# A change to a kernel

A Trainium2 kernel in raw Bass. Each change is traced through the code before it is run; then its result is given, and at the end why.

## The inputs

From the reference program:

~~~python
kernel_name = 'mk_perceiver_d2_seqx_r4_9baca3'
~~~

The reference program's inputs, by name, type and shape:

~~~text
x: float32 [1, 128, 256]
ctx_1024: float32 [1, 12544, 256]
mask_BxSxS2_bf1: bool [1, 128, 12544]
L0_xattn_Wq: float32 [256, 256]
L0_xattn_Wkv: float32 [256, 512]
L0_xattn_Wo: float32 [256, 256]
L0_attn_Wq: float32 [256, 768]
L0_attn_Wk: float32 [256, 768]
L0_attn_Wv: float32 [256, 1536]
L0_attn_Wg: float32 [256, 1536]
L0_attn_Wo: float32 [1536, 256]
L0_attn_conv_q: float32 [768, 4]
L0_attn_conv_k: float32 [768, 4]
L0_attn_conv_v: float32 [1536, 4]
L0_attn_Wgk: float32 [256, 12]
L0_attn_Wb: float32 [256, 12]
L0_attn_b_b: float32 [12]
L0_attn_A_log: float32 [12]
L0_attn_dt_bias: float32 [12]
L0_attn_g_norm_weight: float32 [128]
L0_ffn_router_w: float32 [8, 256]
L0_ffn_router_b: float32 [8]
L0_ffn_expert_w: float32 [8, 256, 256]
L0_ffn_expert_b: float32 [8, 256]
L1_xattn_Wq: float32 [256, 256]
L1_xattn_bq: float32 [256]
L1_xattn_Wk: float32 [256, 256]
L1_xattn_bk: float32 [256]
L1_xattn_Wv: float32 [256, 256]
L1_xattn_bv: float32 [256]
L1_attn_Wqkv: float32 [768, 256]
L1_attn_Wout: float32 [256, 256]
L1_attn_Wgate: float32 [256, 256]
L1_attn_bgate: float32 [256]
L1_attn_decay_param: float32 [16]
L1_ffn_Wg: float32 [256, 8]
L1_ffn_bg: float32 [8]
L1_ffn_We: float32 [8, 256, 256]
L1_ffn_be: float32 [8, 256]
~~~

## The kernel

This version passes the check below. Parts that the changes do not touch are left out, as marked.

~~~python
from contextlib import ExitStack
import concourse.bass as bass
from concourse import mybir
F32 = mybir.dt.float32
BF16 = mybir.dt.bfloat16
U8 = mybir.dt.uint8
ALU = mybir.AluOpType
ACT = mybir.ActivationFunctionType
AX = mybir.AxisListType
P = 128
D = 256
DC = D // P
M = 12544
CT = 7
# ... lines 15 to 19 left out
LOWEST = -float(2.0 ** 101)
H0, D0 = 4, 64
S0 = D0 ** -0.5
H1, D1 = 16, 16
S1 = D1 ** -0.5
K_TERM = (0, 1, 0, 1, 2, 0)
Q_TERM = (0, 0, 1, 1, 0, 2)
NJ = len(K_TERM)
KROWS = NJ * D1
KONES = KROWS + 3
# ... lines 30 to 37 left out
E = 8
HL, DL = 16, 16
def build(nc, a, out):
# ... lines 41 to 43 left out
    def S(name):
        if name not in sems:
            sems[name] = nc.alloc_semaphore(name)
        return sems[name]
    def renew(keep):
        old = [sems.pop(name) for name in list(sems) if name not in keep]
        counts.clear()
        nc.clear_and_free_semaphores(old)
        with nc.Block() as block:
            @block.gpsimd
            def _(pool):
                pool.nop()
    def some(value):
        return not (isinstance(value, int) and value <= 0)
    def nth(name):
        counts[name] = counts.get(name, 0) + 1
        return counts[name]
# ... lines 61 to 64 left out
    def sb(st, name, shape, dt=F32):
        return st.enter_context(nc.sbuf_tensor(name, shape, dt))
    def running_maximum(dve, x, c, s, mx, top, run, reads, steps):
        dve.wait_ge(S("smread" + x), reads * (c + 1))
        dve.tensor_reduce(top[:], mx[:], AX.X, ALU.max).then_inc(S("maxstep" + x), 1)
        dve.wait_ge(S("maxstep" + x), steps * c + 1)
        dve.tensor_tensor(run[:, s], run[:, 1 - s], top[:], ALU.max).then_inc(S("maxstep" + x), 1)
        dve.wait_ge(S("maxstep" + x), steps * c + 2)
    with ctx:
        bank = [ctx.enter_context(nc.psum_tensor(f"bank{i}", [P, 512], F32)) for i in range(8)]
        bankb = [b[:].bitcast(BF16) for b in bank]
        keep = ctx.enter_context(ExitStack())
        xres = sb(keep, "xres", [P, D])
        ident = sb(keep, "ident", [P, P])
        identb = sb(keep, "identb", [P, P], BF16)
        onesb = sb(keep, "onesb", [P, P], BF16)
# ... lines 81 to 88 left out
        hT = sb(keep, "hT", [P, DC, P])
        def ln_dve(dve, tag):
            dve.bn_stats(stats[:], xres[:]).then_inc(S(tag + "_stats"), 1)
            dve.wait_ge(S(tag + "_stats"), nth(tag + "_stats"))
            dve.bn_aggr(mv[:], stats[:]).then_inc(S(tag + "_var"), 1)
            dve.wait_ge(S(tag + "_var"), nth(tag + "_var"))
            dve.wait_ge(S(tag + "_rstd"), 2)
            dve.tensor_scalar(xn[:], xres[:], mv[:, 0:1], rstd[:, 0:1], ALU.subtract, ALU.mult).then_inc(S(tag + "_xn"), 1)
            dve.wait_ge(S(tag + "_xn"), nth(tag + "_xn"))
        def ln_pool(pool, tag):
            pool.wait_ge(S(tag + "_var"), 1)
            pool.tensor_scalar(rstd[:], mv[:, 1:2], LN_EPS, None, ALU.add).then_inc(S(tag + "_rstd"), 1)
            pool.wait_ge(S(tag + "_rstd"), nth(tag + "_rstd"))
            pool.tensor_tensor(rstd[:], rstd[:], mhalf[:, 0:1], ALU.pow).then_inc(S(tag + "_rstd"), 1)
            pool.wait_ge(S(tag + "_rstd"), nth(tag + "_rstd"))
        def ln_pe(pe, tag, b):
            pe.wait_ge(S(tag + "_xn"), 1)
            for k in range(DC):
                ins = pe.transpose(bank[b][:, k * P:(k + 1) * P], xn[:, k * P:(k + 1) * P], ident[:])
            ins.then_inc(S(tag + "_xnT"), 1)
        def ln_act(act, tag, b):
# ... lines 110 to 117 stand in the diff
        Wo = sb(gw, "Wo", [P, NH, D])
        Wgb = sb(gw, "Wgb", [P, DC, 2 * NH])
# ... lines 120 to 123 left out
        def load_delta_weights(eng):
            def get(dst, src):
                eng.dma_start(dst, src).then_inc(S("gw_in"), 16)
# ... lines 127 to 135 left out
            get(convw[:, 2 * KB:], wcols(a["L0_attn_conv_v"], VB))
            get(gbias[:, 0:NH], a["L0_attn_dt_bias"].partition_broadcast(P))
# ... lines 138 to 144 stand in the diff
        xa = ExitStack()
        Wo0 = sb(xa, "Wo0", [P, DC, D])
# ... lines 147 to 174 left out
        def chunk_of(c):
            return ctx_rows[bass.ds(c * CH, CH), :].rearrange("(t p) d -> p t d", p=P)
        with nc.Block() as block:
            @block.sync
            def _(sp):
                sp.dma_start(xres[:], a["x"].rearrange("b q d -> (b q) d")).then_inc(S("x_in"), 16)
                sp.dma_start(Wq0[:], wcols(a["L0_xattn_Wq"])).then_inc(S("wq0_in"), 16)
                sp.dma_start(Wkv0[:], wcols(a["L0_xattn_Wkv"])).then_inc(S("wkv0_in"), 16)
                sp.dma_start(Wo0[:], wcols(a["L0_xattn_Wo"])).then_inc(S("wo0_in"), 16)
            @block.gpsimd
            def _(pool):
# ... lines 186 to 188 left out
                pool.memset(ident[:], 0.0).then_inc(S("ident"), 1)
                pool.wait_ge(S("ident"), nth("ident"))
                pool.affine_select(out=ident[:], in_=ident[:], compare_op=ALU.not_equal, fill=1.0, base=0,
                                              pattern=[[-1, P]], channel_multiplier=1).then_inc(S("ident"), 1)
                pool.wait_ge(S("ident"), nth("ident"))
                ln_pool(pool, "ln0")
                pool.tensor_copy(identb[:], ident[:]).then_inc(S("identb"), 1)
                pool.wait_ge(S("identb"), nth("identb"))
                pool.memset(onesb[:], 1.0).then_inc(S("onesb"), 1)
                pool.wait_ge(S("onesb"), nth("onesb"))
# ... lines 199 to 209 left out
                pool.memset(run0[:], LOWEST).then_inc(S("run0_lowest"), 1)
            @block.vector
            def _(dve):
                dve.memset(q0[:], 0.0).then_inc(S("q0_zero"), 1)
                dve.wait_ge(S("x_in"), 16)
                ln_dve(dve, "ln0")
                dve.wait_ge(S("q0_zero"), 1)
                dve.wait_ge(S("q0_psum"), 1)
                for b in range(DC):
                    for e in range(2):
                        r = slice(e * D0, (e + 1) * D0)
                        dve.tensor_scalar(q0[r, b, e, :], bank[1][r, b * P:(b + 1) * P], S0, None,
                                          ALU.mult).then_inc(S("q0"), 1)
            @block.tensor
            def _(pe):
                pe.wait_ge(S("ident"), 2)
                ln_pe(pe, "ln0", 0)
                pe.wait_ge(S("ln0_hT"), 1)
                pe.wait_ge(S("wq0_in"), 16)
                for b in range(DC):
                    for k in range(DC):
                        ins = pe.matmul(bank[1][:, b * P:(b + 1) * P], Wq0[:, k, b * P:(b + 1) * P], hT[:, k, :],
                                        start=(k == 0), stop=(k == DC - 1))
                ins.then_inc(S("q0_psum"), 1)
            @block.scalar
            def _(act):
                ln_act(act, "ln0", 0)
# ... lines 237 to 249 left out
        with nc.Block() as block:
            @block.sync
            def _(sp):
                def load(c, s):
                    if some(4 * (c - 1)):
                        sp.wait_ge(S("xp0"), 4 * (c - 1))
                    sp.dma_start(ctx0[:, s], chunk_of(c)).then_inc(S(f"ctx0_{s}"), 16)
                    if some(c - 1):
                        sp.wait_ge(S("pen0"), c - 1)
                    sp.dma_start(mask0[:, s], mask_rows[:, bass.ds(c * CH, CH)]).then_inc(S(f"mask0_{s}"), 16)
                load(0, 0)
                load(1, 1)
                def step(c, s, n):
                    load(c + 2, s)
                step(0, 0, 0)
                with sp.Fori(0, (NCH - 4) // 2) as i:
                    step(i * 2 + 1, 1, i)
                    step(i * 2 + 2, 0, i + 1)
                step(NCH - 3, 1, None)
            @block.tensor
            def _(pe):
# ... lines 271 to 358 left out
            def _(dve):
# ... lines 360 to 423 left out
                def last(c, s, n):
# ... lines 425 to 430 left out
            def _(act):
# ... lines 432 to 513 left out
        with nc.Block() as block:
            @block.gpsimd
            def _(pool):
# ... lines 517 to 574 left out
            def _(dve):
# ... lines 576 to 607 left out
                dve.tensor_tensor(gp[:], gp[:], ge[:, 0:NH], ALU.add).then_inc(S("gstep"), 1)
# ... lines 609 to 640 left out
                for g in range(NG):
# ... lines 642 to 644 left out
                    dve.tensor_tensor(X[:, hb(g)], bc(ident[:], 1, [P, GH, P]), X[:, hb(g)], ALU.subtract).then_inc(S("XU"), 1)
# ... lines 646 to 651 left out
                for g in range(NG):
# ... lines 653 to 655 left out
                    dve.tensor_tensor(U[:, hb(g)], bc(ident[:], 1, [P, GH, P]), U[:, hb(g)], ALU.subtract).then_inc(S("XU"), 1)
# ... lines 657 to 661 left out
                for n in range(1, len(LEVELS) - 1):
                    for g in range(NG):
                        dve.wait_ge(S("XZ"), NG * (n - 1) + g + 1)
                        dve.tensor_tensor(X[:, hb(g)], X[:, hb(g)], b4(3 + g), ALU.subtract).then_inc(S("X"), 1)
                        dve.wait_ge(S("ZU"), NG * (n - 1) + g + 1)
                        dve.tensor_tensor(U[:, hb(g)], U[:, hb(g)], b4(g), ALU.subtract).then_inc(S("U"), 1)
                for g in range(NG):
                    dve.wait_ge(S("dmm"), g + 1)
                    dve.wait_ge(S("w"), g + 1)
                    dve.tensor_tensor(dl[:, hb(g)], w[:, hb(g)], b4(g), ALU.subtract).then_inc(S("dl"), 1)
# ... lines 672 to 679 left out
                    dve.tensor_tensor(oh[:, hb(g)], oh[:, hb(g)], bc(ss[:, hb(g)], 2, [P, GH, DV]), ALU.mult).then_inc(S("on"), 1)
                dve.wait_ge(S("x2_psum"), 1)
                dve.tensor_tensor(xres[:], xres[:], bank[6][:, 0:D], ALU.add).then_inc(S("x2"), 1)
                dve.wait_ge(S("x2"), nth("x2"))
            @block.scalar
# ... lines 685 to 690 stand in the diff
                act.wait_ge(S("ge_in"), 1)
                act.activation(ge[:], ge[:], ACT.Exp).then_inc(S("ge"), 1)
# ... lines 693 to 722 left out
                for g in range(NG):
                    act.wait_ge(S("AT_psum"), g + 1)
                    act.copy(AT[:, hb(g)], b4((3, 4, 3)[g])).then_inc(S("AT"), 1)
                for n in range(1, len(LEVELS) - 1):
                    for g in range(NG):
                        act.wait_ge(S("Zmm"), NG * (n - 1) + g + 1)
                        act.copy(Z[:, hb(g)], b4(g)).then_inc(S("Z"), 1)
                for g in range(NG):
                    act.wait_ge(S("wmm"), g + 1)
                    act.copy(w[:, hb(g)], b4(3 + g)).then_inc(S("w"), 1)
                for g in range(NG):
                    act.wait_ge(S("zmm"), g + 1)
                    act.copy(Z[:, hb(g)], b4(g)).then_inc(S("z"), 1)
# ... lines 736 to 742 left out
                for g in range(NG):
                    act.wait_ge(S("oT_psum"), g + 1)
                    act.copy(oT[:, hb(g)], b4(g)).then_inc(S("oT"), 1)
            @block.tensor
            def _(pe):
# ... lines 748 to 755 left out
                for k in range(DC):
                    ins = pe.transpose(bank[7][:, k * P:(k + 1) * P], o0[:, k * P:(k + 1) * P], ident[:])
                ins.then_inc(S("o0T_psum"), 1)
                pe.wait_ge(S("o0T"), 1)
                pe.wait_ge(S("wo0_in"), 16)
# ... lines 761 to 766 stand in the diff
                for k in range(DC):
# ... lines 768 to 773 stand in the diff
                            ins = pe.matmul(bank[g][:, j * P:(j + 1) * P], Wc[:, k, b * P:(b + 1) * P], hT[:, k, :],
                                            start=(k == 0), stop=(k == DC - 1))
                    ins.then_inc(S("cproj"), 1)
                for g, b in enumerate((6, 0, 1)):
# ... lines 778 to 854 left out
                ins.then_inc(S("x2_psum"), 1)
# ... lines 856 to 862 stand in the diff
            rw = sb(mo, "rw" + tag, [E, D])
            rb = sb(mo, "rb" + tag, [P, E])
            eb = sb(mo, "eb" + tag, [E, D])
            order = sb(mo, "order" + tag, [P, E])
            lg = sb(mo, "lg" + tag, [P, E])
            lx = sb(mo, "lx" + tag, [P, E])
# ... lines 869 to 877 left out
            def product(pe, g):
                pe.wait_ge(S(n("eT")), 2 * g + 2)
# ... lines 880 to 884 left out
            with nc.Block() as block:
                @block.sync
                def _(sp):
                    if router_rows:
                        sp.dma_start(rw[:], router).then_inc(S(n("rw_in")), 16)
                    else:
# ... lines 891 to 896 stand in the diff
                        sp.wait_ge(S("out"), 16)
                @block.gpsimd
                def _(pool):
# ... lines 900 to 907 stand in the diff
                        for k in range(DC):
                            ins = pe.transpose(bank[1][:, k * E:(k + 1) * E], rw[:, k * P:(k + 1) * P], ident[0:E, 0:E])
                        ins.then_inc(S(n("rwT_psum")), 1)
                        pe.wait_ge(S(n("rwT")), 1)
                    pe.wait_ge(S(n("ln_hT")), 1)
# ... lines 913 to 929 stand in the diff
                    pe.transpose(bank[1][0:E, 0:P], wt[:], ident[:]).then_inc(S(n("wtT_psum")), 1)
                    pe.wait_ge(S(n("wtT")), 1)
                    pe.wait_ge(S(n("eb_in")), 16)
# ... lines 933 to 946 stand in the diff
                    act.wait_ge(S(n("wtT_psum")), 1)
                    act.copy(wtT[:], bank[1][0:E, 0:P]).then_inc(S(n("wtT")), 1)
                @block.vector
                def _(dve):
                    ln_dve(dve, n("ln"))
                    dve.wait_ge(S(n("rb_in")), 16)
                    dve.wait_ge(S(n("logits_psum")), 1)
                    dve.tensor_tensor(lg[:], bank[2][:, 0:E], rb[:], ALU.add).then_inc(S(n("step")), 1)
# ... lines 955 to 957 left out
                    dve.tensor_scalar(lx[:], lg[:], best[:, 0:1], None, ALU.subtract).then_inc(S(n("shifted")), 1)
                    dve.wait_ge(S(n("shifted")), nth(n("shifted")))
                    dve.wait_ge(S(n("order")), E)
                    for r in range(top):
                        if r:
                            dve.scalar_tensor_tensor(out=lg[:], in0=pick[:], scalar=LOWEST, in1=lg[:], op0=ALU.mult,
                                                         op1=ALU.add).then_inc(S(n("step")), 1)
# ... lines 965 to 975 left out
                        if r:
                            dve.tensor_tensor(chosen[:], chosen[:], pick[:], ALU.add).then_inc(S(n("step")), 1)
# ... lines 978 to 984 left out
                    dve.tensor_reduce(total[:], ex[:] if top == 1 else wt[:], AX.X, ALU.add).then_inc(S(n("step")), 1)
# ... lines 986 to 990 left out
                    for e in range(E):
                        dve.wait_ge(S(n("y")), e // 2 + 1)
                        dve.scalar_tensor_tensor(out=xres[:], in0=bank[(5, 6, 7, 0)[e // 2]][:, (e % 2) * D:(e % 2 + 1) * D],
                                                     scalar=wt[:, e:e + 1], in1=xres[:], op0=ALU.mult, op1=ALU.add).then_inc(S(n("step")), 1)
                        dve.wait_ge(S(n("step")), nth(n("step")))
                    dve.wait_ge(S(n("bias_psum")), 1)
# ... lines 997 to 1007 stand in the diff
        acc1 = sb(xb, "acc1", [P, H1, D1 + 1])
        bv1 = sb(xb, "bv1", [P, D])
        rd1 = sb(xb, "rd1", [P, H1])
        o1 = sb(xb, "o1", [P, D])
        l1 = ExitStack()
        VW = H1 * (D1 + 1) + D1 - 1
# ... lines 1014 to 1020 stand in the diff
        kf = sb(l1, "kf", [P, 2, HCH])
        kt3 = sb(l1, "kt3", [P, 3, DC, CH], BF16)
        mx1 = sb(l1, "mx1", [P, H1, 2])
        top1 = sb(l1, "top1", [P, H1])
        run1 = sb(l1, "run1", [P, 2, H1])
        dm1 = sb(l1, "dm1", [P, 2, H1])
        f1 = sb(l1, "f1", [P, 2, H1])
        HP = 32
        neg1 = sb(l1, "neg1", [P, H1])
        n31 = sb(l1, "n31", [P, 3, HP], BF16)
        n3T1 = sb(l1, "n3T1", [3 * HP, 2, P], BF16)
        p1 = sb(l1, "p1", [P, 4, GH * P])
        ots1 = sb(l1, "ots1", [P, GH * P])
# ... lines 1034 to 1104 stand in the diff
            (("T0",), ("V0",)), (("T1",), ()), (("T2",), ("V1",)), (("T3",), ()), (("S0",), ("S1",)),
            (("S2", "K0", "S3"), ("S4",)), (("S5",), ("S6",)), (("S7",), ("S8",)), (("S9", "K1", "S10"), ("S11",)),
# ... lines 1107 to 1109 left out
            ((), ()), ((), ()), ((), ()))
        def early(op):
# ... lines 1112 to 1118 stand in the diff
                last_kv = [done for done in PRO1 if done[0][0] in "KV"][-1:]
                PRO1.append((op[:-1], int(op[-1]), last_kv[0][:2] if last_kv else None))
        def steps1(eng, step):
            step(0, 0, 0, True, True)
            with eng.Fori(0, (NCH - 4) // 2) as i:
# ... lines 1124 to 1135 left out
        def parts(eng, c, k):
            half, b = k // 2, k % 2
            cols = slice(half * HCH, (half + 1) * HCH)
            eng.wait_ge(S("kread1"), 4 * c + k + 1)
            eng.tensor_tensor(kt3[:, 1, b, cols], kf[:, k % 2, :], kt3[:, 0, b, cols], ALU.subtract).then_inc(S("k21"), 1)
            eng.wait_ge(S("k21"), 4 * c + k + 1)
            eng.tensor_tensor(kf[:, k % 2, :], kf[:, k % 2, :], kt3[:, 0, b, cols], ALU.subtract).then_inc(S("kr1"), 1)
            eng.wait_ge(S("kr1"), 4 * c + k + 1)
            eng.tensor_tensor(kt3[:, 2, b, cols], kf[:, k % 2, :], kt3[:, 1, b, cols], ALU.subtract).then_inc(S("k31"), 1)
        with nc.Block() as block:
            @block.sync
            def _(sp):
                def load(c, s):
                    if some(4 * (c - 1)):
                        sp.wait_ge(S("xp1"), 4 * (c - 1))
                    sp.dma_start(ctx1[:, s], chunk_of(c)).then_inc(S(f"ctx1_{s}"), 16)
# ... lines 1152 to 1167 left out
                def rows(c, s):
                    sp.wait_ge(S("n3T1"), c + 1)
                    for k in range(3):
                        sp.dma_start(qrows[KROWS + k:KROWS + k + 1, s],
                                     n3T1[k * HP:k * HP + H1, s, :]).then_inc(S(f"mrow1_{s}"), 16)
                sp.wait_ge(S("q3"), 3)
                sp.dma_start(qscr.rearrange("k (b p) q -> p (k b) q", b=DC),
                             q3[:].rearrange("p k b q -> p (k b) q")).then_inc(S("qscr"), 16)
                sp.wait_ge(S("qscr"), 16)
                for s in range(2):
                    for j in range(NJ):
                        sp.dma_start(qrows[j * D1:(j + 1) * D1, s],
                                     qscr[Q_TERM[j]].rearrange("(h d) q -> d h q", d=D1)).then_inc(S("qrows_in"), 16)
                store(0, 0, 0)
                gather(0, 0, 0)
                load(2, 0)
# ... lines 1184 to 1190 stand in the diff
                def step(c, s, n, two, one):
                    if one and not (isinstance(c, int) and c == 0):
                        gather(c + 1, 1 - s, n + s)
                    if two and not (isinstance(c, int) and c == NCH - 3):
# ... lines 1195 to 1197 left out
                    if one:
                        rows(c + 1, 1 - s)
# ... lines 1200 to 1205 stand in the diff
            @block.tensor
            def _(pe):
                def bank_free(last_kv):
                    if last_kv:
                        op, c = last_kv
                        pe.wait_ge(S("kread1" if op[0] == "K" else "vread1"), 4 * c + int(op[1:]) + 1)
                def side(op, c, s, n, last_kv=None):
# ... lines 1213 to 1219 left out
                    if op[0] == "T":
                        if k == 0:
                            pe.wait_ge(S(f"ctx1_{s}"), 16 * n + 16)
# ... lines 1223 to 1231 left out
                    elif op[0] == "K":
# ... lines 1233 to 1235 left out
                        for i in range(DC):
                            ins = pe.matmul(bank[KV1][:, 0:HCH], WT1[:, 1, i, b * P:(b + 1) * P],
# ... lines 1238 to 1240 left out
                    elif op[0] == "S":
                        h, half = k // 2, k % 2
                        if k == 0:
                            pe.wait_ge(S(f"krows_{s}"), 16 * NJ * (n + 1))
                            if isinstance(c, int) and c == 0:
                                pe.wait_ge(S("qrows_in"), 16 * 2 * NJ)
                                pe.wait_ge(S("krows_ones"), 16)
                        if k == 2:
                            pe.wait_ge(S("ctxT1"), min(4 * (c + 2), 4 * NCH) if isinstance(c, int) else 4 * (c + 2))
                        elif some(2 * H1 * c + max(k - 2, 0)):
                            pe.wait_ge(S("smread1"), 2 * H1 * c + max(k - 2, 0))
                        pe.matmul(bank[SM1[k % 3]][:, 0:HCH], qrows[0:KROWS, s, h, :],
                                  krows[0:KROWS, s, h, half * HCH:(half + 1) * HCH],
                                  start=True, stop=True).then_inc(S("sm1"), 1)
                    elif op[0] == "V":
                        t0, nt = VG[k]
                        bank_free(last_kv)
                        for t in range(nt):
                            for i in range(DC):
                                ins = pe.matmul(bank[KV1][:, t * D:(t + 1) * D],
# ... lines 1261 to 1266 stand in the diff
                        pe.transpose(bankb[XP1][0:3 * HP, 0:P], n31[:].rearrange("p k h -> p (k h)"),
                                     identb[:]).then_inc(S("mt1"), 1)
                def scores(c, s, n, u):
# ... lines 1270 to 1272 left out
                    if some(UNITS * c + u - 1):
# ... lines 1274 to 1294 left out
                def turn(c):
                    pe.wait_ge(S("ots1"), c + 1)
                    pe.wait_ge(S("acc1"), 2 * c + 1)
# ... lines 1298 to 1313 left out
                turn(NCH - 1)
            @block.vector
# ... lines 1316 to 1322 stand in the diff
                        dve.wait_ge(S("sm1"), 2 * H1 * c + k + 1)
                        dve.tensor_reduce(mx1[:, h, half:half + 1], bank[SM1[k % 3]][:, 0:HCH], AX.X,
                                          ALU.max).then_inc(S("smread1"), 1)
                    elif op[0] == "M":
                        running_maximum(dve, "1", c, s, mx1, top1, run1, 2 * H1, 6)
                        dve.tensor_scalar(neg1[:], run1[:, s], -1.0, None, ALU.mult).then_inc(S("maxstep1"), 1)
                        if some(c):
                            dve.wait_ge(S("mt1"), c)
                        dve.tensor_scalar(n31[:, 0, 0:H1], run1[:, s], -1.0, None, ALU.mult).then_inc(S("maxstep1"), 1)
                        if some(c - 1):
                            dve.wait_ge(S("f1"), c - 1)
                        dve.tensor_tensor(dm1[:, s], run1[:, 1 - s], run1[:, s], ALU.subtract).then_inc(S("dm1"), 1)
                        dve.wait_ge(S("maxstep1"), 6 * c + 4)
                        dve.tensor_tensor(neg1[:], neg1[:], n31[:, 0, 0:H1], ALU.subtract).then_inc(S("maxstep1"), 1)
                        dve.wait_ge(S("maxstep1"), 6 * c + 5)
                        dve.tensor_copy(n31[:, 1, 0:H1], neg1[:]).then_inc(S("maxstep1"), 1)
                        dve.wait_ge(S("maxstep1"), 6 * c + 6)
                        dve.tensor_tensor(n31[:, 2, 0:H1], neg1[:], n31[:, 1, 0:H1], ALU.subtract).then_inc(S("n31"), 1)
                def rescale(c, s):
                    dve.wait_ge(S("acc1"), 2 * c + 1)
                    dve.wait_ge(S("f1"), c + 1)
                    dve.tensor_tensor(acc1[:], acc1[:], bc(f1[:, s, :], 2, [P, H1, D1 + 1]), ALU.mult).then_inc(S("acc1"), 1)
                    dve.wait_ge(S("acc1"), 2 * c + 2)
                    dve.wait_ge(S("ob1"), c + 1)
# ... lines 1347 to 1352 stand in the diff
                    if not (isinstance(c, int) and c == 0):
# ... lines 1354 to 1358 left out
            def _(act):
                def side(op, c, s, n):
                    k = int(op[1:])
                    if op[0] == "T":
# ... lines 1363 to 1366 left out
                        act.copy(ctxT1[:, s, h, t0 * P:(t0 + nt) * P], bank[XP1][:, 0:nt * P]).then_inc(S("ctxT1"), 1)
                    elif op[0] == "K":
# ... lines 1369 to 1376 left out
                        act.activation(kt3[:, 0, b, cols], bank[KV1][:, 0:HCH], ACT.Identity,
                                       bias=b1[:, 1, b:b + 1]).then_inc(S("kread1"), 1)
                    elif op[0] == "V":
                        t0, nt = VG[k]
                        act.wait_ge(S("vmm1"), 4 * c + k + 1)
                        if some(UNITS * (c - 1)):
                            act.wait_ge(S("pv1"), UNITS * (c - 1))
# ... lines 1384 to 1389 stand in the diff
                        act.wait_ge(S("dm1"), c + 1)
                        act.activation(f1[:, s, :], dm1[:, s, :], ACT.Exp).then_inc(S("f1"), 1)
                def softmax(c, s, u):
                    act.wait_ge(S("st1"), UNITS * c + u + 1)
                    if some(UNITS * c + u - 3):
                        act.wait_ge(S("pv1"), UNITS * c + u - 3)
                    act.activation(p1[:, u % 4, :], bank[ST1[u % 2]][:], ACT.Exp).then_inc(S("exp1"), 1)
                def read_out(c):
                    act.wait_ge(S("pv1"), UNITS * (c + 1))
                    act.wait_ge(S("acc1"), 2 * c + 1)
                    act.copy(ots1[:], bank[OT1][:]).then_inc(S("ots1"), 1)
                for op, c, _ in PRO1:
                    side(op, c, c, 0)
                def step(c, s, n, two, one):
                    if not (isinstance(c, int) and c == 0):
# ... lines 1405 to 1426 left out
        with nc.Block() as block:
            @block.sync
            def _(sp):
                dp = a["L1_attn_decay_param"].rearrange("(c h) -> c h", c=DC)
                for c in range(DC):
                    sp.dma_start(dec[:, c:c + 1], dp[c].unsqueeze(1).to_broadcast([HL // DC, DL]).unsqueeze(2)
                                 ).then_inc(S("dec_in"), 16)
                sp.dma_start(bg[:], a["L1_attn_bgate"].rearrange("(c p) -> p c", c=DC),
                             allow_slow_non_contiguous=True).then_inc(S("bg_in"), 16)
            @block.gpsimd
            def _(pool):
                pool.memset(blk16[:], 1.0).then_inc(S("blk16"), 1)
                pool.wait_ge(S("blk16"), nth("blk16"))
                v = blk16[:].rearrange("p (b u) -> p b u", u=DL)
                pool.affine_select(out=v, in_=v, compare_op=ALU.is_ge, fill=0.0, base=0,
                                              pattern=[[-DL, P // DL], [0, DL]], channel_multiplier=1).then_inc(S("blk16"), 1)
                pool.wait_ge(S("blk16"), nth("blk16"))
                pool.affine_select(out=v, in_=v, compare_op=ALU.is_ge, fill=0.0, base=DL - 1,
                                              pattern=[[DL, P // DL], [0, DL]], channel_multiplier=-1).then_inc(S("blk16"), 1)
                pool.wait_ge(S("blk16"), nth("blk16"))
                ln_pool(pool, "ln3")
            @block.vector
            def _(dve):
                dve.reciprocal(rd1[:], acc1[:, :, D1]).then_inc(S("lstep"), 1)
                dve.wait_ge(S("lstep"), nth("lstep"))
                o3 = o1[:].rearrange("p (h d) -> p h d", h=H1)
                dve.tensor_tensor(o3, acc1[:, :, 0:D1], bc(rd1[:], 2, [P, H1, D1]), ALU.mult).then_inc(S("lstep"), 1)
                dve.wait_ge(S("lstep"), nth("lstep"))
                dve.wait_ge(S("bv1_in"), 16)
                dve.tensor_tensor(o1[:], o1[:], bv1[:], ALU.add).then_inc(S("lstep"), 1)
                dve.wait_ge(S("lstep"), nth("lstep"))
                dve.tensor_tensor(xres[:], xres[:], o1[:], ALU.add).then_inc(S("lstep"), 1)
# ... lines 1459 to 1461 left out
                dve.tensor_scalar(dec[:], dec[:], 1.0, None, ALU.add).then_inc(S("lstep"), 1)
# ... lines 1463 to 1476 left out
                dve.wait_ge(S("eng"), 1)
                dve.tensor_tensor(q4, q4, ng[:], ALU.add).then_inc(S("lstep"), 1)
# ... lines 1479 to 1481 left out
                for c in range(DC):
                    d = dec[:, c:c + 1].to_broadcast([P, P])
                    dve.tensor_tensor_scan(scan[:, 2 + c], d, qkv[:, 2 + c], 0.0, ALU.mult, ALU.add).then_inc(S("lstep"), 1)
# ... lines 1485 to 1500 left out
                dve.tensor_tensor(kvp[:], ol[:], qkv[:, 4:6], ALU.subtract).then_inc(S("lstep"), 1)
                dve.wait_ge(S("lstep"), nth("lstep"))
                dve.wait_ge(S("egate"), DC)
                dve.tensor_scalar(gl[:], gl[:], 1.0, None, ALU.add).then_inc(S("lstep"), 1)
# ... lines 1505 to 1509 left out
                dve.tensor_tensor(kvp[:], kvp[:], qkv[:, 4:6], ALU.add).then_inc(S("mixed"), 1)
                dve.wait_ge(S("mixed"), nth("mixed"))
                dve.wait_ge(S("x5_psum"), 1)
                dve.tensor_tensor(xres[:], xres[:], bank[6][:, 0:D], ALU.add).then_inc(S("x5"), 1)
                dve.wait_ge(S("x5"), nth("x5"))
            @block.scalar
            def _(act):
                act.wait_ge(S("dec_in"), 16 * DC)
                act.activation(dec[:], dec[:], ACT.Exp, scale=-1.0).then_inc(S("edec"), 1)
                for i in range(5):
                    act.wait_ge(S("lT_psum"), i + 1)
                    act.copy(lT[:, :, 2 * i:2 * i + 2, :], bank[1 + i % 2][:].rearrange("p (k c o) -> p k c o", k=DC, c=2)
                             ).then_inc(S("lT"), 1)
                ln_act(act, "ln3", 0)
                act.wait_ge(S("qkv_psum"), 1)
                act.copy(qkv[:, 0:4], b4(3)).then_inc(S("qkv"), 1)
                act.wait_ge(S("qkv_psum"), 2)
                act.copy(qkv[:, 4:6], bank[4][:, 0:D].rearrange("p (c t) -> p c t", c=2)).then_inc(S("qkv"), 1)
                act.wait_ge(S("ng"), 1)
                act.activation(ng[:], ng[:], ACT.Exp).then_inc(S("eng"), 1)
                act.wait_ge(S("gate_psum"), 1)
                act.wait_ge(S("nbg"), 1)
                for c in range(DC):
                    act.activation(gl[:, c], bank[5][:, c * P:(c + 1) * P], ACT.Exp, scale=-1.0,
                                   bias=bg[:, c:c + 1]).then_inc(S("egate"), 1)
            @block.tensor
            def _(pe):
# ... lines 1537 to 1569 left out
                                    start=(k == 0), stop=(k == DC - 1))
                ins.then_inc(S("x5_psum"), 1)
# ... lines 1572 to 1579 stand in the diff
    from concourse import mybir as _mybir
    from concourse.bass_utils import run_bass_kernel_spmd as _run
# ... lines 1582 to 1593 left out
~~~

## The check

Each version is built for the chip and then run in the instruction-level simulator with its race detector on. The run must end, and the outputs must be finite and agree with the reference within bounds. A version can fail by a data race, a semaphore race, a deadlock, NaN or inf, wrong values, a read of memory that it has not written, or a refusal by the build. The simulator fills memory that was never written with NaN and refuses most reads of bytes that still belong to an earlier tile.

## Change 1, to the kernel above

~~~diff
--- before.py
+++ after.py
@@ -110,8 +110,8 @@
             act.wait_ge(S(tag + "_xnT"), 1)
             act.copy(hT[:].rearrange("p k t -> p (k t)"), bank[b][:, 0:D]).then_inc(S(tag + "_hT"), 1)
         raw1 = sb(keep, "raw1", [P, 3, DC, D])
-        er = ExitStack()
-        ew0 = sb(er, "ew0", [P, E * DC, D])
+        WT1 = sb(keep, "WT1", [P, 3, DC, D])
+        ew = sb(keep, "ew", [P, E * DC, D])
         gw = ExitStack()
         Wc = sb(gw, "Wc", [P, DC, CB * P])
         Wg = sb(gw, "Wg", [P, DC, NH * DV])
@@ -138,7 +138,7 @@
             get(gbias[:, NH:], a["L0_attn_b_b"].partition_broadcast(P))
             get(nA[:], a["L0_attn_A_log"].partition_broadcast(P))
             get(gnw[:], a["L0_attn_g_norm_weight"].partition_broadcast(P))
-            eng.dma_start(ew0[:], a["L0_ffn_expert_w"].rearrange("e (c p) d -> p (e c) d", p=P)).then_inc(S("ew0_in"), 16)
+            eng.dma_start(ew[:], a["L0_ffn_expert_w"].rearrange("e (c p) d -> p (e c) d", p=P)).then_inc(S("ew0_in"), 16)
             for k, name in enumerate(("L1_xattn_Wq", "L1_xattn_Wk", "L1_xattn_Wv")):
                 eng.dma_start(raw1[:, k], wcols(a[name])).then_inc(S("raw1_in"), 16)
         GW_LOADS = 14
@@ -685,6 +685,9 @@
             def _(act):
                 act.wait_ge(S("o0T_psum"), 1)
                 act.copy(oT0[:].rearrange("p k t -> p (k t)"), bank[7][:, 0:D]).then_inc(S("o0T"), 1)
+                for w_ in range(3):
+                    act.wait_ge(S("WT1_psum"), w_ + 1)
+                    act.copy(WT1[:, w_].rearrange("p k o -> p (k o)"), bank[3 + w_][:]).then_inc(S("WT1"), 1)
                 ln_act(act, "ln1", 7)
                 act.wait_ge(S("gw_in"), 16 * GW_LOADS)
                 act.activation(nA[:], nA[:], ACT.Exp).then_inc(S("nA"), 1)
@@ -761,6 +764,13 @@
                 for k in range(DC):
                     ins = pe.matmul(bank[6][:, 0:D], oT0[:, k, :], Wo0[:, k, :], start=(k == 0), stop=(k == DC - 1))
                 ins.then_inc(S("x1_psum"), 1)
+                pe.wait_ge(S("raw1_in"), 48)
+                for w_ in range(3):
+                    for k in range(DC):
+                        for c in range(DC):
+                            ins = pe.transpose(bank[3 + w_][:, (k * DC + c) * P:(k * DC + c + 1) * P],
+                                               raw1[:, w_, c, k * P:(k + 1) * P], ident[:])
+                    ins.then_inc(S("WT1_psum"), 1)
                 ln_pe(pe, "ln1", 7)
                 pe.wait_ge(S("ln1_hT"), 1)
                 pe.wait_ge(S("gw_in"), 16 * GW_LOADS)
@@ -768,6 +778,8 @@
                     ins = pe.matmul(bank[7][:, 0:2 * NH], hT[:, k, :], Wgb[:, k, :], start=(k == 0), stop=(k == DC - 1))
                 ins.then_inc(S("gates_psum"), 1)
                 for g in range(CB // GH):
+                    if g >= 3:
+                        pe.wait_ge(S("WT1"), g - 2)
                     for j in range(GH):
                         b = g * GH + j
                         for k in range(DC):
@@ -856,7 +868,7 @@
         gd.close()
         xa.close()
         gw.close()
-        def experts(tag, ew, router, router_rows, router_bias, expert_bias, top, last):
+        def experts(tag, router, router_rows, router_bias, expert_bias, top, last, loads=None, clears=None):
             mo = ExitStack()
             eT = sb(mo, "eT" + tag, [P, DC, E, D])
             rwT = sb(mo, "rwT" + tag, [P, DC, E])
@@ -891,6 +903,8 @@
                         sp.dma_start(rwT[:], wcols(router)).then_inc(S(n("rw_in")), 16)
                     sp.dma_start(rb[:], router_bias.partition_broadcast(P)).then_inc(S(n("rb_in")), 16)
                     sp.dma_start(eb[:], expert_bias).then_inc(S(n("eb_in")), 16)
+                    if loads:
+                        loads(sp)
                     if last:
                         sp.wait_ge(S(n("x")), 1)
                         sp.dma_start(out.rearrange("b q d -> (b q) d"), xres[:]).then_inc(S("out"), 16)
@@ -900,8 +914,21 @@
                     for e in range(E):
                         pool.memset(order[:, e:e + 1], float(E - e)).then_inc(S(n("order")), 1)
                     ln_pool(pool, n("ln"))
+                    if clears:
+                        clears(pool)
                 @block.tensor
                 def _(pe):
+                    def expert(i):
+                        if i >= 2:
+                            pe.wait_ge(S(n("eT")), i - 1)
+                        for k in range(DC):
+                            for c in range(DC):
+                                ins = pe.transpose(bank[3 + i % 2][:, (k * DC + c) * P:(k * DC + c + 1) * P],
+                                                   ew[:, i * DC + c, k * P:(k + 1) * P], ident[:])
+                        ins.then_inc(S(n("eT_psum")), 1)
+                    pe.wait_ge(S(tag + "ew_in" if last else "ew0_in"), 16)
+                    expert(0)
+                    expert(1)
                     ln_pe(pe, n("ln"), 0)
                     pe.wait_ge(S(n("rw_in")), 16)
                     if router_rows:
@@ -913,17 +940,9 @@
                     for k in range(DC):
                         ins = pe.matmul(bank[2][:, 0:E], hT[:, k, :], rwT[:, k, :], start=(k == 0), stop=(k == DC - 1))
                     ins.then_inc(S(n("logits_psum")), 1)
-                    pe.wait_ge(S(tag + "ew_in" if last else "ew0_in"), 16)
-                    for i in range(E):
-                        if i >= 2:
-                            if some(i - 1):
-                                pe.wait_ge(S(n("eT")), i - 1)
-                        for k in range(DC):
-                            for c in range(DC):
-                                ins = pe.transpose(bank[3 + i % 2][:, (k * DC + c) * P:(k * DC + c + 1) * P],
-                                                   ew[:, i * DC + c, k * P:(k + 1) * P], ident[:])
-                        ins.then_inc(S(n("eT_psum")), 1)
-                        if i >= 2 and i % 2:
+                    for i in range(2, E):
+                        expert(i)
+                        if i % 2:
                             product(pe, i // 2 - 1)
                     product(pe, E // 2 - 1)
                     pe.wait_ge(S(n("wt")), 1)
@@ -933,14 +952,18 @@
                     pe.matmul(bank[2][:, 0:D], wtT[:], eb[:], start=True, stop=True).then_inc(S(n("bias_psum")), 1)
                 @block.scalar
                 def _(act):
+                    def expert(i):
+                        act.wait_ge(S(n("eT_psum")), i + 1)
+                        act.copy(eT[:, :, i, :], bank[3 + i % 2][:].rearrange("p (k o) -> p k o", k=DC)
+                                 ).then_inc(S(n("eT")), 1)
+                    expert(0)
+                    expert(1)
                     if router_rows:
                         act.wait_ge(S(n("rwT_psum")), 1)
                         act.copy(rwT[:].rearrange("p k e -> p (k e)"), bank[1][:, 0:DC * E]).then_inc(S(n("rwT")), 1)
                     ln_act(act, n("ln"), 0)
-                    for i in range(E):
-                        act.wait_ge(S(n("eT_psum")), i + 1)
-                        act.copy(eT[:, :, i, :], bank[3 + i % 2][:].rearrange("p (k o) -> p k o", k=DC)
-                                 ).then_inc(S(n("eT")), 1)
+                    for i in range(2, E):
+                        expert(i)
                         if i == 2:
                             act.wait_ge(S(n("shifted")), 1)
                             act.activation(ex[:], lx[:], ACT.Exp).then_inc(S(n("ex")), 1)
@@ -997,11 +1020,6 @@
                     dve.tensor_tensor(xres[:], xres[:], bank[2][:, 0:D], ALU.add).then_inc(S(n("x")), 1)
                     dve.wait_ge(S(n("x")), nth(n("x")))
             mo.close()
-        renew(("ew0_in", "raw1_in"))
-        experts("moe0", ew0, a["L0_ffn_router_w"], True, a["L0_ffn_router_b"], a["L0_ffn_expert_b"], 1, False)
-        er.close()
-        fw = ExitStack()
-        ew1 = sb(fw, "ew1", [P, E * DC, D])
         lw = ExitStack()
         lraw = sb(lw, "lraw", [P, 10, D])
         xb = ExitStack()
@@ -1014,7 +1032,6 @@
         qrows = sb(l1, "qrows", [KONES, 2, H1, P], BF16)
         krows = sb(l1, "krows", [KONES, 2, H1, CH], BF16)
         v1 = sb(l1, "v1", [P, 2, CT, VW])
-        WT1 = sb(l1, "WT1", [P, 3, DC, D])
         b1 = sb(l1, "b1", [P, 2, DC])
         ctx1 = sb(l1, "ctx1", [P, 2, CT, D])
         ctxT1 = sb(l1, "ctxT1", [P, 2, DC, CH])
@@ -1034,71 +1051,28 @@
         kscr = nc.dram_tensor("kscr", (2, 3, D, CH), BF16).ap()
         qscr = nc.dram_tensor("qscr", (3, D, P), BF16).ap()
         q3 = sb(l1, "q3", [P, 3, DC, P], BF16)
-        raw = ExitStack()
-        qf = sb(raw, "qf", [P, DC, P])
-        with nc.Block() as block:
-            @block.sync
-            def _(sp):
-                for c in range(2):
-                    sp.dma_start(ctx1[:, c], chunk_of(c)).then_inc(S(f"ctx1_{c}"), 16)
-                for k, name in enumerate(("L1_xattn_bq", "L1_xattn_bk")):
-                    sp.dma_start(b1[:, k, :], a[name].rearrange("(c p) -> p c", c=DC),
-                                 allow_slow_non_contiguous=True).then_inc(S("b1_in"), 16)
-                sp.dma_start(bv1[:], a["L1_xattn_bv"].partition_broadcast(P)).then_inc(S("bv1_in"), 16)
-                sp.dma_start(krows[KROWS:KONES].rearrange("p s h (r c) -> p (s h r) c", c=P),
-                             onesb[KROWS:KONES].unsqueeze(1).to_broadcast([3, 2 * H1 * CT, P])
-                             ).then_inc(S("krows_ones"), 16)
-            @block.gpsimd
-            def _(pool):
-                ln_pool(pool, "ln2")
-                v = v1[:].rearrange("p s t w -> p (s t) w")
-                pool.memset(v[:, :, 0:H1 * (D1 + 1)].rearrange("p t (h d) -> p t h d", h=H1)[:, :, :, D1],
-                            1.0).then_inc(S("v1_ones"), 1)
-                pool.memset(v[:, :, H1 * (D1 + 1):], 0.0).then_inc(S("v1_ones"), 1)
-                pool.memset(n31[:], 0.0).then_inc(S("n31_zero"), 1)
-                pool.memset(acc1[:], 0.0).then_inc(S("acc1"), 1)
-                pool.memset(run1[:], LOWEST).then_inc(S("run1_lowest"), 1)
-            @block.tensor
-            def _(pe):
-                ln_pe(pe, "ln2", 0)
-                pe.wait_ge(S("raw1_in"), 48)
-                for w_ in range(3):
-                    for k in range(DC):
-                        for c in range(DC):
-                            ins = pe.transpose(bank[1 + w_][:, (k * DC + c) * P:(k * DC + c + 1) * P],
-                                               raw1[:, w_, c, k * P:(k + 1) * P], ident[:])
-                    ins.then_inc(S("WT1_psum"), 1)
-                pe.wait_ge(S("WT1"), 1)
-                pe.wait_ge(S("ln2_hT"), 1)
-                for b in range(DC):
-                    for k in range(DC):
-                        ins = pe.matmul(bank[4][:, b * P:(b + 1) * P], WT1[:, 0, k, b * P:(b + 1) * P], hT[:, k, :],
-                                        start=(k == 0), stop=(k == DC - 1))
-                ins.then_inc(S("q1_psum"), 1)
-            @block.scalar
-            def _(act):
-                ln_act(act, "ln2", 0)
-                for w_ in range(3):
-                    act.wait_ge(S("WT1_psum"), w_ + 1)
-                    act.copy(WT1[:, w_].rearrange("p k o -> p (k o)"), bank[1 + w_][:]).then_inc(S("WT1"), 1)
-            @block.vector
-            def _(dve):
-                ln_dve(dve, "ln2")
-                dve.wait_ge(S("b1_in"), 32)
-                dve.wait_ge(S("q1_psum"), 1)
-                for b in range(DC):
-                    dve.tensor_scalar(qf[:, b], bank[4][:, b * P:(b + 1) * P], b1[:, 0, b:b + 1], S1,
-                                                ALU.add, ALU.mult).then_inc(S("qf"), 1)
-                    dve.wait_ge(S("qf"), nth("qf"))
-                dve.tensor_copy(q3[:, 0], qf[:]).then_inc(S("q3"), 1)
-                dve.wait_ge(S("q3"), nth("q3"))
-                dve.tensor_tensor(qf[:], qf[:], q3[:, 0], ALU.subtract).then_inc(S("qf"), 1)
-                dve.wait_ge(S("qf"), nth("qf"))
-                dve.tensor_copy(q3[:, 1], qf[:]).then_inc(S("q3"), 1)
-                dve.wait_ge(S("q3"), nth("q3"))
-                dve.tensor_tensor(q3[:, 2], qf[:], q3[:, 1], ALU.subtract).then_inc(S("q3"), 1)
-                dve.wait_ge(S("q3"), nth("q3"))
-        raw.close()
+        qf = sb(l1, "qf", [P, DC, P])
+        def l1_loads(sp):
+            for c in range(2):
+                sp.dma_start(ctx1[:, c], chunk_of(c)).then_inc(S(f"ctx1_{c}"), 16)
+            for k, name in enumerate(("L1_xattn_bq", "L1_xattn_bk")):
+                sp.dma_start(b1[:, k, :], a[name].rearrange("(c p) -> p c", c=DC),
+                             allow_slow_non_contiguous=True).then_inc(S("b1_in"), 16)
+            sp.dma_start(bv1[:], a["L1_xattn_bv"].partition_broadcast(P)).then_inc(S("bv1_in"), 16)
+            sp.dma_start(krows[KROWS:KONES].rearrange("p s h (r c) -> p (s h r) c", c=P),
+                         onesb[KROWS:KONES].unsqueeze(1).to_broadcast([3, 2 * H1 * CT, P])
+                         ).then_inc(S("krows_ones"), 16)
+        def l1_clears(pool):
+            v = v1[:].rearrange("p s t w -> p (s t) w")
+            pool.memset(v[:, :, 0:H1 * (D1 + 1)].rearrange("p t (h d) -> p t h d", h=H1)[:, :, :, D1],
+                        1.0).then_inc(S("v1_ones"), 1)
+            pool.memset(v[:, :, H1 * (D1 + 1):], 0.0).then_inc(S("v1_ones"), 1)
+            pool.memset(n31[:], 0.0).then_inc(S("n31_zero"), 1)
+            pool.memset(acc1[:], 0.0).then_inc(S("acc1"), 1)
+            pool.memset(run1[:], LOWEST).then_inc(S("run1_lowest"), 1)
+        renew(("ew0_in",))
+        experts("moe0", a["L0_ffn_router_w"], True, a["L0_ffn_router_b"], a["L0_ffn_expert_b"], 1, False,
+                l1_loads, l1_clears)
         XP1, KV1, SM1, ST1, OT1, OB1 = 0, 1, (2, 3, 0), (4, 5), 6, 7
         UNITS = CT * H1 // GH
         PLAN1 = (
@@ -1112,7 +1086,7 @@
             return op[0] in "TK"
         ALL1 = tuple(op for before, after in PLAN1 for op in before + after)
         PRO1 = []
-        for ops in ("T00 T10 K00 T20 K10 T30 K20 T01 K30 T11 V00 T21 V10 T31 V20 V30 K01",
+        for ops in ("T00 T10 K00 L00 T20 K10 Q00 T30 K20 T01 K30 T11 V00 T21 V10 T31 V20 V30 K01",
                     *(" ".join(f"S{8 * j + i}0" for i in range(8)) + (f" K{j + 1}1" if j < 3 else "") for j in range(4)),
                     "M00"):
             for op in ops.split():
@@ -1184,7 +1158,7 @@
                 store(1, 1, 0)
                 rows(0, 0)
                 gather(1, 1, 0)
-                sp.dma_start(ew1[:], a["L1_ffn_We"].rearrange("e (c p) d -> p (e c) d", p=P)).then_inc(S("moe1ew_in"), 16)
+                sp.dma_start(ew[:], a["L1_ffn_We"].rearrange("e (c p) d -> p (e c) d", p=P)).then_inc(S("moe1ew_in"), 16)
                 for k, name in enumerate(("L1_attn_Wqkv", "L1_attn_Wout", "L1_attn_Wgate")):
                     o = (0, 6, 8, 10)
                     sp.dma_start(lraw[:, o[k]:o[k + 1]], wcols(a[name], o[k + 1] - o[k])).then_inc(S("lraw_in"), 16)
@@ -1200,6 +1174,7 @@
                 steps1(sp, step)
             @block.gpsimd
             def _(pool):
+                ln_pool(pool, "ln2")
                 with pool.Fori(1, NCH) as c:
                     for k in range(4):
                         parts(pool, c, k)
@@ -1261,6 +1236,15 @@
                                                 ctxT1[:, s, i, (t0 + t) * P:(t0 + t + 1) * P], WT1[:, 2, i, :],
                                                 start=(i == 0), stop=(i == DC - 1))
                         ins.then_inc(S("vmm1"), 1)
+                    elif op[0] == "L":
+                        ln_pe(pe, "ln2", 4)
+                    elif op[0] == "Q":
+                        pe.wait_ge(S("ln2_hT"), 1)
+                        for b in range(DC):
+                            for i in range(DC):
+                                ins = pe.matmul(bank[5][:, b * P:(b + 1) * P], WT1[:, 0, i, b * P:(b + 1) * P],
+                                                hT[:, i, :], start=(i == 0), stop=(i == DC - 1))
+                        ins.then_inc(S("q1_psum"), 1)
                     else:
                         pe.wait_ge(S("n31"), c + 1)
                         pe.wait_ge(S("ctxT1"), min(4 * (c + 2), 4 * NCH) if isinstance(c, int) else 4 * (c + 2))
@@ -1316,7 +1300,22 @@
             def _(dve):
                 def side(op, c, s, n):
                     k = int(op[1:])
-                    if op[0] == "K" and isinstance(c, int) and c == 0:
+                    if op[0] == "Q":
+                        dve.wait_ge(S("b1_in"), 32)
+                        dve.wait_ge(S("q1_psum"), 1)
+                        for b in range(DC):
+                            dve.tensor_scalar(qf[:, b], bank[5][:, b * P:(b + 1) * P], b1[:, 0, b:b + 1], S1,
+                                                        ALU.add, ALU.mult).then_inc(S("qf"), 1)
+                            dve.wait_ge(S("qf"), nth("qf"))
+                        dve.tensor_copy(q3[:, 0], qf[:]).then_inc(S("q3"), 1)
+                        dve.wait_ge(S("q3"), nth("q3"))
+                        dve.tensor_tensor(qf[:], qf[:], q3[:, 0], ALU.subtract).then_inc(S("qf"), 1)
+                        dve.wait_ge(S("qf"), nth("qf"))
+                        dve.tensor_copy(q3[:, 1], qf[:]).then_inc(S("q3"), 1)
+                        dve.wait_ge(S("q3"), nth("q3"))
+                        dve.tensor_tensor(q3[:, 2], qf[:], q3[:, 1], ALU.subtract).then_inc(S("q3"), 1)
+                        dve.wait_ge(S("q3"), nth("q3"))
+                    elif op[0] == "K" and isinstance(c, int) and c == 0:
                         parts(dve, c, k)
                     elif op[0] == "S":
                         h, half = k // 2, k % 2
@@ -1347,6 +1346,7 @@
                     dve.tensor_tensor(acc1[:], acc1[:],
                                       bank[OB1][:].rearrange("p (h d) -> p h d", h=H1)[:, :, 0:D1 + 1],
                                       ALU.add).then_inc(S("acc1"), 1)
+                ln_dve(dve, "ln2")
                 for op, c, _ in PRO1:
                     side(op, c, c, 0)
                 def step(c, s, n, two, one):
@@ -1384,6 +1384,8 @@
                         act.copy(v1[:, s, t0:t0 + nt, 0:H1 * (D1 + 1)].rearrange("p t (h d) -> p t h d", h=H1)[:, :, :, 0:D1],
                                  bank[KV1][:, 0:nt * D].rearrange("p (t h d) -> p t h d", t=nt, h=H1)
                                  ).then_inc(S("vread1"), 1)
+                    elif op[0] == "L":
+                        ln_act(act, "ln2", 4)
                     elif op[0] == "M":
                         act.wait_ge(S("mt1"), c + 1)
                         act.copy(n3T1[:, s, :], bankb[XP1][0:3 * HP, 0:P]).then_inc(S("n3T1"), 1)
@@ -1572,8 +1574,7 @@
         la.close()
         xb.close()
         lw.close()
-        experts("moe1", ew1, a["L1_ffn_Wg"], False, a["L1_ffn_bg"], a["L1_ffn_be"], 2, True)
-        fw.close()
+        experts("moe1", a["L1_ffn_Wg"], False, a["L1_ffn_bg"], a["L1_ffn_be"], 2, True)
 def kernel(**inputs):
     import numpy as _np
     import concourse.bacc as _bacc
~~~

### Trace

1. The hunks, in order.
 - Setup: `er`/`ew0` leave. `WT1` (6144 B per partition) and a shared `ew` (16384 B) enter `keep`.
 - Weight load: the target becomes `ew`, still on `ew0_in`.
 - Delta block, scalar: three copies bank 3..5 -> `WT1`, with `WT1_psum` and `WT1`.
 - Delta block, tensor: wait `raw1_in` 48, then twelve transposes into banks 3..5; for `g >= 3`, wait `WT1`.
 - `experts`: parameter `ew` goes; `loads` and `clears` come; experts 0 and 1 move to the front on PE and ACT.
 - L1 set-up: `fw`/`ew1` go, `WT1` leaves `l1`, and `qf` joins it.
 - The L1 preparation block is removed. Its loads and memsets go into moe0, and its layernorm and q projection go into the main L1 block as `ln2`, `L00` and `Q00`, on banks 4 and 5.
 - `renew` keeps only `ew0_in`. The L1 expert weights land in `ew`. moe1's call and `fw.close()` change.

2. `WT1` in the delta block. For w_=0..2 PE writes all 512 columns of bank 3+w_; ACT waits `WT1_psum` 1, 2, 3 and copies. Can the cproj loop overwrite those banks early? `pe.wait_ge(S("WT1"), g - 2)` gives g=3 -> 1, g=4 -> 2, g=5 -> 3, which matches bank[g]. Banks 6 and 7 stand apart. ACT's `o0T` copy precedes the new waits, and PE's `o0T` wait precedes the transposes, so there is no cycle. Closed.

3. `raw1_in`. It is waited at 48 (three loads of 16) before PE reads `raw1`. The later `renew(("ew0_in",))` clears it after that block, when nothing still waits on it. `WT1` and `WT1_psum` are cleared there too, with no printed waiter left in L1. Closed.

4. `ew` is shared by the two layers. moe0's PE waits `ew0_in` 16 and reads all eight experts. The L1 DMA into `ew` is issued in the later block, incrementing `moe1ew_in`, and moe1 waits for that name because `last` is true. Every moe0 transpose has been matched by an ACT wait on `eT_psum` up to 8, so the rewrite cannot meet a read. Closed.

5. Reordered experts. PE does experts 0 and 1 (banks 3, 4), then layernorm, router and logits. Expert 2 waits `eT` 1 and writes bank 3; expert 3 waits `eT` 2 and writes bank 4; i=7 waits `eT` 6. Product 0 follows i=3 and waits `eT` 2; product 3 comes last and waits 8. ACT copies experts 0 and 1 before `rwT` and `ln_act`. Neither copy depends on DVE or the router, so ACT reaches `rwT` and `ln_act`. At i=2 ACT waits `shifted`, which needs from PE only the logits it has already issued. No cycle.

6. Space. Does `l1` with `mo` on top fit? Taking CH=896, HCH=448 and GH=4 from the shapes, `l1` is: qrows 8192, krows 57344, v1 16072, b1 16, ctx1 14336, ctxT1 14336, kf 3584, kt3 10752, small maxima 640, n31 192, n3T1 512, p1 8192, ots1 2048, q3 1536, qf 1024, in all 138776. `xb` is 3200 and `lraw` 10240. The printed part of `keep` is about 31.7 KB. Printed `mo` is 16384 + 64 + 1024 + 1024 and small tiles. The sum is about 203 KB against about 208 KiB, the SBUF that the Trainium skill gives as usable. Unprinted small tiles remain, so this leans to fitting without being exact.

7. Prologue names. `L00` becomes ("L0", 0) and `Q00` becomes ("Q0", 0). PE has branches for both before its `else`; ACT handles L and skips Q; DVE handles Q and skips L. PE's sequence is T0 T1 K0 L T2 K1 Q. `ln_pe` waits `ln2_xn`, given by DVE's `ln_dve`, which precedes its prologue loop; pool's `ln_pool` precedes its Fori. Q waits `ln2_hT`, which ACT gives right after K0. DVE handles parts for K0, then Q, then parts for K1. ACT's later K copies can depend on K0's parts, which DVE finishes before Q. No cycle appears.

8. Banks 4 and 5 against the scores. Bank 4: PE's wait on `ln2_hT` comes after ACT's read, so later writes are safe. Bank 5: does a score matmul overwrite it while DVE reads it for `qf`? DVE finishes `q3` at 3; SP does `sp.wait_ge(S("q3"), 3)`, then the qscr and qrows DMAs; PE's S0 waits `qrows_in` 192. The S operations precede scores, so the chain closes this.

9. Memsets in moe0. `v1`, `n31`, `acc1` and `run1` are written by pool instructions of the moe0 block, and consumers are in the next block, as they were relative to the old block. `acc1` still counts 1, fitting `2 * c + 1`. Closed.

10. Waits that left with the removed block, DMA by DMA. `ctx1_{s}` is waited by PE at T0 with 16*n+16. `krows_ones` is waited by PE at S0. `bv1_in` is waited in the later DVE block. `b1_in` was waited by DVE in the removed block, so the whole main block came after it. Now its only printed wait is inside DVE's Q: `dve.wait_ge(S("b1_in"), 32)`.

11. Who reads `b1`, and when? ACT's K does `act.activation(kt3[:, 0, b, cols], bank[KV1][:, 0:HCH], ACT.Identity, bias=b1[:, 1, b:b + 1])`. `K00` stands before `L00` and `Q00` in PRO1. Its producers are PE's K0 matmuls, which depend on T0 and T1 and thus on `ctx1_0`. DVE's `b1_in` wait comes after DVE's parts for K0, and those wait `kread1` 1, the increment of that very activation. So the DVE wait is necessarily after the ACT read and cannot order it.

12. Can another edge order the `b1` load before K00? SP issues it in moe0 after both `ctx1` DMAs and waits on none of them there. The wait on `ctx1_0` says nothing about a different DMA: the Trainium skill's page on DMA says that neither queue nor engine orders DMAs, and that only the full completion count shows the data has landed. The end of the moe0 block joins engines; the later explicit waits on `ctx1` and `krows_ones` treat the loads as possibly in flight across it. ACT prints no instruction between `def _(act):` and `def side`. Part of ACT's K branch is left out, but the diff adds no wait there, and the old structure required none.

13. Later K copies: K1 on ACT also precedes Q in the prologue, so it has the same gap. Steady chunks come after DVE's Q through the `qrows_in` chain and are ordered.

14. Weighing. The one fault found is the bias `b1` read by ACT at K00 without any printed edge from its DMA. It is likely that the bytes have landed by then, so values would probably be right, but an unordered DMA write against an ACT read is what the race detector reports. Space is the second risk. Expected: a data race on `b1`, met at the first K copy of the L1 prologue.

Verdict before the run: it fails with a data race (chance of passing: 12 in 100).

### Result

The version failed with a data race.

~~~text
RaceCondition: Single-core race (core 0)
READ(b1) without proper synchronization with prior op WRITE(b1) that updates b1_in to 32, but this READ only waited on b1_in >= 0 since its last clear or decrement (1 increments before that are not counted). The prior op is SDMA packets on HWDGE queue of SP (qSPDynamicHW) engines 0,1,2,3,4,5,6,7,8,9,10,11,12,13,14,15 (#38 on engine 0).
Prior Instruction I-2817 :  SP DMACopy out=[dt.float32@b1_set+2:[[4, 128], [1, 2], [1, 1]]] in=[dt.float32@L1_xattn_bk_set:[[1, 128], [128, 2], [1, 1]]] queue=qSPDynamicHW mode=Copy oob_is_err=True cce_op=AluOpType.bypass single_packet=False ant_dge_precooked=True  update:S[b1_in]+=16
Current Instruction I-6791 : ACT Activation wait:S[kmm1]>=1 out=[dt.float32@kf_set:[[896, 128], [1, 448]]] in=[dt.float32@bank1_set:[[512, 128], [1, 448]], dt.float32@b1_set+2:[[4, 128], [1, 1]], 1, 0] func=ActivationFunctionType.Identity 
~~~

## Trying a fix

Steps 10 to 13 found this fault. Step 11's K00 activation is I-6791; I-2817 is the `L1_xattn_bk` load of `b1`, which takes `b1_in` to 32. ACT needs its own wait for 32, placed once before `PRO1` to cover every K copy.

~~~diff
--- before.py
+++ after.py
@@ -1401,4 +1401,5 @@
                     act.wait_ge(S("acc1"), 2 * c + 1)
                     act.copy(ots1[:], bank[OT1][:]).then_inc(S("ots1"), 1)
+                act.wait_ge(S("b1_in"), 32)
                 for op, c, _ in PRO1:
                     side(op, c, c, 0)
~~~

Both bias loads, 16 each, are counted before ACT reads `b1`, and later K copies follow in ACT's order. SP issues them in the moe0 block without needing anything from the L1 block, so no cycle arises. No space or count changes, and DVE's wait stays. The remaining risk is a fault that this race hid, in the new bank 4 and 5 work or in left-out lines; the traced chains there look sound. Chance of passing: 88 in 100.

The patched version passed the check.

The pass confirms that ACT's wait for 32 removes the race and that no other fault shows in this check; the patched version was not run on a chip. The patch cures the fault, and the change stays whole. ACT's T00 and T10 copies, which read no bias, now wait too. The text before the patch misnames one line: I-6791 writes `kf_set`, so it is a left-out activation of the same K copy, while step 11 quotes the activation into `kt3[:, 0, b, cols]`. Both read the bias, and the new wait stands before both.

## Why change 1 failed

What decides is the rule for a load on the Trainium skill's DMA page: only the full completion count shows that its data landed. The block end is no such count for this load of SP, and a wait on DVE orders ACT's read only if that read comes after the wait.

In the passing kernel the removed preparation block held the DVE wait, and the main block, where ACT reads `b1`, came after it.

On a chip the hazard is real by that page: a late load would give a wrong bias. That it would land late is not run.

The trace in hindsight. The forecast before the first run was right. Steps 10, 11 and 12 decided it, and they hold.

Step 7 is false in one place: `K10` stands before `Q00` in PRO1, so DVE runs `parts` for K0, then `parts` for K1, and only then Q. Its finding of no cycle stands, and DVE's `b1_in` wait only falls later. Step 6 took CH=896, HCH=448 and GH=4 from unprinted lines; the message's 448 agrees with HCH. Its total was left inexact, and the build reaching the simulator settles that it fits. Step 12 rested in part on ACT's left-out K lines; the message shows one of them, the activation into `kf`, with no wait on `b1_in`. The bank, `ew` and prologue closures of steps 2 to 9 drew no earlier report, and the patched version passes with all those lines as the change left them.

To carry over. When a preparation block is dissolved into a later one, list each load's completion wait and check that every engine reading that buffer still comes after one, the scalar engine's bias operand included.
